# A change to a kernel

A Trainium2 kernel in raw Bass. Each change is traced through the code before it is run; then its result is given, and at the end why.

## The kernel

This version passes the check below. Parts that the changes do not touch are left out, as marked.

~~~python
from contextlib import ExitStack
import concourse.bass as bass
from concourse import mybir
F32 = mybir.dt.float32
F32R = mybir.dt.float32r
U32 = mybir.dt.uint32
ALU = mybir.AluOpType
ACT = mybir.ActivationFunctionType
AX_X = mybir.AxisListType.X
P = 128
LN_EPS, QK_EPS, RMS_EPS = 1e-5, 1e-8, 1e-6
GELU_CUBIC = 0.044715
GELU_SCALE = 0.7978845608028654
STAGE_SLOT = {
    "norm_x": 0, "latents_t": 1, "cross_scores": 2, "gelu_t": 3, "cross_out": 4,
    "norm_1": 5, "qkv": 6, "head_norm": 8, "scores": 8, "probs": 9, "values": 10, "project": 11,
    "norm_2": 12, "tokens_t": 13, "route": 14, "weights_t": 15,
}
SLOT_STRIDE = 2
FFN_START = 16
FFN_PER_SLOT = 3
SPLIT_START = 12
SPLITS_PER_SLOT = 2
RING = 4
SPLIT = 2
def bass_perceiver_block(nc, x, ctx_rows, ctx_cols, wqkv, bqkv, head_w, wo, bo, gate_w, rms_w, w12_d, w3,
                         ident, score_bias, batch_head_mask, value_mask, expert_ids, out):
    N, D = x.shape
    NB, S = ctx_cols.shape[1], ctx_cols.shape[2]
    T = N // NB
    BT = P // T
    NT = N // P
    SC = S // P
    NKV = value_mask.shape[1]
    KV = wqkv.shape[1] - D >> 1
    HD = KV // NKV
    QK = D + KV
    E = gate_w.shape[1]
    CHUNKS = w12_d.shape[2] // P
    DE = w12_d.shape[2] // E
    HALF = 2 * P
    TPH = HALF // P
    HALVES = N // HALF
    YW = KV + NKV
    plan = [(STAGE_SLOT[s] + SLOT_STRIDE * q, q, n, s) for q in range(NT) for n, s in enumerate(STAGE_SLOT)]
    for i in range(HALVES * CHUNKS):
        first = FFN_START + i // FFN_PER_SLOT
        plan.append((max(first, STAGE_SLOT["weights_t"] + 1 + SLOT_STRIDE * (TPH * (i // CHUNKS + 1) - 1)), NT, i, "expert"))
    for i in range(CHUNKS // SPLIT):
        plan.append((SPLIT_START + i // SPLITS_PER_SLOT, NT + 1, i, "split"))
    plan = [(s, n if s in ("expert", "split") else q) for _, q, n, s in sorted(plan)]
    BANKS = [
        {"cross_scores": "act_done", "scores": "pre_done"},
        {"gelu_t": "actT_done", "probs": "probsT_done", "weights_t": "w_bcast_done"},
        {"latents_t": "xnT0_done", "norm_1": "xn1T_rep_done", "tokens_t": "yT_hi_done"},
        {"cross_out": "x1_done", "qkv": "v_biased", "values": "y_heads_done", "project": "x2_done",
         "route": "logits_copied"},
    ]
    FREED_BY = {}
    for bank in BANKS:
        users = [(stage, q) for stage, q in plan if stage in bank]
        for (before, q0), user in zip(users, users[1:]):
            FREED_BY[user] = bank[before], (2 if before == "weights_t" else 1) * (q0 + 1)
    with ExitStack() as stack:
        def sb(name, shape, dt=F32):
            return stack.enter_context(nc.sbuf_tensor(name, shape, dt))
        def pb(name):
            return stack.enter_context(nc.psum_tensor(name, [P, 512], F32))
        def sem(name):
            return stack.enter_context(nc.semaphore(name))
# ... lines 71 to 73 left out
        wqkv_sb = sb("wqkv_sb", [P, QK + KV])
        bqkv_sb = sb("bqkv_sb", [P, QK + KV])
        head_sb = sb("head_sb", [P, QK])
# ... lines 77 to 81 left out
        w_bcast = ctx_c[:, 0:E, :]
        w3_sb = ctx_r[:, 0:2 * BT, :, :].rearrange("p b c d -> p (b c) d")[:, 0:CHUNKS, :]
        ident_sb = sb("ident_sb", [P, P])
        bias_sb = sb("bias_sb", [P, NKV, T])
        bh_mask = sb("bh_mask", [P, BT * NKV])
        v_mask = sb("v_mask", [P, NKV])
# ... lines 88 to 94 left out
        minus_half = sb("minus_half", [P, D // HD + NKV])
        xn = sb("xn", [P, 3, NT, D])
        xnT = sb("xnT", [P, 3, NT, P])
        xn1T_rep = sb("xn1T_rep", [P, 2, BT, NKV, T])
        gelu_rows = sb("gelu_rows", [P, 2, S])
        actT = sb("actT", [P, 2, SC, P])
        x1 = sb("x1", [P, NT, D])
        qk = sb("qk", [P, NT, QK])
        qk_sq = sb("qk_sq", [P, 2, QK])
        qk_ms = sb("qk_ms", [P, NT, QK // HD])
        qk_rs = sb("qk_rs", [P, NT, QK // HD])
        v_biased = sb("v_biased", [P, 2, BT, KV])
        v_all = sb("v_all", [P, NT, BT, YW])
        qkT = sb("qkT", [P, NT, QK])
        k_blocks = sb("k_blocks", [P, 2, BT * NKV, T])
        pre = sb("pre", [P, 2, BT * NKV, T])
        row_max = sb("row_max", [P, NT, BT * NKV])
        probs = sb("probs", [P, 2, BT * NKV, T])
# ... lines 113 to 129 left out
        w_first = sb("w_first", [P, NT, E])
        w_second = sb("w_second", [P, NT, E])
        w_full = sb("w_full", [P, NT, E])
        logit_sb = sb("logit_sb", [P, NT, E])
        ffn_t = sb("ffn_t", [P, 2, HALF])
        ffn_u = sb("ffn_u", [P, 2, HALF])
        ffn_v = sb("ffn_v", [P, 3, HALF])
        ffn_h = sb("ffn_h", [P, 3, HALF])
        combT = sb("combT", [P, HALVES, HALF])
        row_ps = pb("row_ps")
        wide_ps = pb("wide_ps")
        small_ps = pb("small_ps")
        outs_ps = pb("outs_ps")
        expert_ps = [pb(f"expert_ps{i}") for i in range(3)]
        comb_ps = pb("comb_ps")
        names = """x_in consts_in attn_in ffn_small_in w3_in
            minus_half_set
            stats0_done stats1_done stats2_done mean0_done mean1_done mean2_done var0_done var1_done var2_done
            rstd0_done rstd1_done rstd2_done xn0_done xn1_done xn2_done xnT0_ps xnT1_ps xnT0_done xnT1_done xn1T_rep_done
            h_done sq_done cubic_done th_done act_done actT_ps actT_done cross_done x1_done
            x1b_done head_w_done sums_set qkv_done qk_done qk_sq_done qk_sum_done qk_ms_done qk_rs_done
            v_biased v_done qk_scaled qk_ready qkT_done k_blocks_done s_done pre_done max_done centred_done
            probs_done probsT_ps probsT_done y_done inv_done y_heads_done yT_heads_done o_done x2_done
            rms_steps rms_done y_tok_done resid_done yT_ps yT_done yT_hi_done yT_lo_done
            logits_done logits_copied top_done top_id_done top_idf_done diff_done exp_done denom_done
            p1_done p2_done w_first_done w_second_done w_full_done w_ps w_bcast_done
            w_hi_done w_lo_done gates_ps tanh_done u_done expert_read h_piece_done h_whole_done down_done
            combT_done out_ps out_ready stored""".split()
        s = {n: sem(n) for n in names}
        w12_in = [sem(f"w12_in{n}") for n in range(RING)]
        ctx_in = [sem(f"ctx_in{q}") for q in range(NT)]
        block = stack.enter_context(nc.Block())
        def batches(q):
            return slice(BT * q, BT * q + BT)
        def tile(q):
            return slice(P * q, P * q + P)
        def half(h):
            return slice(HALF * h, HALF * h + HALF)
        def experts_of(c):
            at, found = 0, []
            while at < P:
                e = (c * P + at) // DE
                n = min((e + 1) * DE - c * P, P) - at
                n = min(n, {0: P, 64: 64}.get(at, 32))
                found.append((e, at, n))
                at += n
            return found
        PIECES = []
# ... lines 178 to 181 left out
        def h_ready(eng, i):
            whole, pieces = PIECES[i]
            if len(experts_of(i % CHUNKS)) == 1:
                eng.wait_ge(s["h_whole_done"], whole)
            else:
                eng.wait_ge(s["h_piece_done"], pieces)
        @block.sync
        def _(sp):
            sp.dma_start(x_sb[:], x.rearrange("(q p) d -> p q d", p=P)).then_inc(s["x_in"], 16)
            sp.dma_start(ident_sb[:], ident).then_inc(s["consts_in"], 16)
            for q in range(NT):
                sp.dma_start(ctx_c[:, batches(q), :], ctx_cols[:, batches(q), :]).then_inc(ctx_in[q], 16)
                sp.dma_start(ctx_r[:, batches(q), :, :], ctx_rows[:, batches(q), :, :]).then_inc(ctx_in[q], 16)
                if q == 0:
                    sp.dma_start(wqkv_sb[:], wqkv).then_inc(s["attn_in"], 16)
                    sp.dma_start(bqkv_sb[:], bqkv.partition_broadcast(P)).then_inc(s["attn_in"], 16)
                    sp.dma_start(head_sb[:], head_w.partition_broadcast(P)).then_inc(s["attn_in"], 16)
                    sp.dma_start(wo_sb[:], wo).then_inc(s["attn_in"], 16)
                    sp.dma_start(bo_sb[:], bo.partition_broadcast(P)).then_inc(s["attn_in"], 16)
                    sp.dma_start(bias_sb[:], score_bias).then_inc(s["attn_in"], 16)
                    sp.dma_start(bh_mask[:], batch_head_mask).then_inc(s["attn_in"], 16)
                    sp.dma_start(v_mask[:], value_mask).then_inc(s["attn_in"], 16)
                    sp.dma_start(gate_sb[:], gate_w).then_inc(s["ffn_small_in"], 16)
                    sp.dma_start(rms_sb[:], rms_w.partition_broadcast(P)).then_inc(s["ffn_small_in"], 16)
                    sp.dma_start(ids_sb[:], expert_ids.partition_broadcast(P)).then_inc(s["ffn_small_in"], 16)
            for n in range(CHUNKS // SPLIT):
                if n >= RING:
                    sp.wait_ge(s["w_lo_done"], n - RING + 1)
                sp.dma_start(w12[:, n % RING, :, :], w12_d[:, :, n * SPLIT * P:(n + 1) * SPLIT * P]).then_inc(w12_in[n % RING], 16)
                if n == RING - 1:
                    sp.wait_ge(s["cross_done"], 2)
                    sp.dma_start(w3_sb, w3).then_inc(s["w3_in"], 16)
            out_v = out.rearrange("(q p) d -> q p d", p=P)
            for q in range(NT):
                sp.wait_ge(s["out_ready"], q + 1)
                sp.dma_start(out_v[q], resid[:, q, :]).then_inc(s["stored"], 16)
            sp.wait_ge(s["stored"], 16 * NT)
        ATTN_IN, FFN_SMALL_IN = 16 * 8, 16 * 3
        @block.tensor
        def _(pe):
            pe.wait_ge(s["consts_in"], 16)
            def bank_free(stage, q):
                if (stage, q) in FREED_BY:
                    signal, count = FREED_BY[stage, q]
                    pe.wait_ge(s[signal], count)
            def transpose_rows(q, src, src_ready, done, stage):
                pe.wait_ge(src_ready, q + 1)
                bank_free(stage, q)
                pe.transpose(small_ps[:, 0:P], src, ident_sb[:]).then_inc(done, 1)
            def down(i):
                h, c = divmod(i, CHUNKS)
                h_ready(pe, i)
                if i == 0:
                    pe.wait_ge(s["w3_in"], 16)
                if c == 0 and h:
                    pe.wait_ge(s["combT_done"], h)
                pe.matmul(comb_ps[:, 0:HALF], w3_sb[:, c, :], ffn_h[:, i % 3, :],
                          start=(c == 0), stop=(c == CHUNKS - 1)).then_inc(s["down_done"], 1)
            for stage, q in plan:
                if stage == "latents_t":
                    transpose_rows(q, xn[:, 0, q, :], s["xn0_done"], s["xnT0_ps"], stage)
                elif stage == "cross_scores":
# ... lines 244 to 267 left out
                elif stage == "qkv":
                    pe.wait_ge(s["xnT1_done"], q + 1)
                    pe.wait_ge(s["attn_in"], ATTN_IN)
                    bank_free(stage, q)
                    pe.matmul(outs_ps[:, 0:QK], xnT[:, 1, q, :], wqkv_sb[:, 0:QK], start=True, stop=True)
                    pe.wait_ge(s["xn1T_rep_done"], q + 1)
                    for j in range(BT):
                        rows = xn1T_rep[:, q % 2, j, :, :].rearrange("p g t -> p (g t)")
                        mm = pe.matmul(outs_ps[:, QK + KV * j:QK + KV * j + KV], rows, wqkv_sb[:, QK:QK + KV],
                                       start=True, stop=True)
                    mm.then_inc(s["qkv_done"], 1)
                elif stage == "scores":
                    pe.wait_ge(s["k_blocks_done"], q + 1)
                    bank_free(stage, q)
                    pe.matmul(row_ps[:, :], qkT[:, q, 0:D], k_blocks[:, q % 2, :, :].rearrange("p a t -> p (a t)"),
# ... lines 283 to 304 left out
                elif stage == "route":
                    pe.wait_ge(s["yT_done"], q + 1)
                    pe.wait_ge(s["ffn_small_in"], FFN_SMALL_IN)
                    bank_free(stage, q)
                    pe.matmul(outs_ps[:, 0:E], yT[:, tile(q)], gate_sb[:], start=True, stop=True).then_inc(s["logits_done"], 1)
                elif stage == "weights_t":
                    pe.wait_ge(s["w_full_done"], q + 1)
                    for part in range(2):
                        if part == 0:
                            bank_free(stage, q)
                        else:
                            pe.wait_ge(s["w_bcast_done"], 2 * q + 1)
                        for k in range(E // 2):
                            e = part * (E // 2) + k
                            mm = pe.matmul(wide_ps[:, P * k:P * k + P], w_full[:, q, e:e + 1].broadcast_to([P, P]),
                                           ident_sb[:], start=True, stop=True)
                        mm.then_inc(s["w_ps"], 1)
                elif stage == "expert":
                    i = q
                    h, c = divmod(i, CHUNKS)
# ... lines 325 to 342 left out
            for q in range(NT):
# ... lines 344 to 349 left out
                pe.transpose(bank[:, 0:P], combT[:, q // TPH, P * (q % TPH):P * (q % TPH) + P],
                             ident_sb[:]).then_inc(s["out_ps"], 1)
        @block.scalar
        def _(act):
            for stage, q in plan:
                if stage == "latents_t":
                    act.wait_ge(s["xnT0_ps"], q + 1)
                    act.activation(xnT[:, 0, q, :], small_ps[:, 0:P], ACT.Copy).then_inc(s["xnT0_done"], 1)
                elif stage == "cross_scores":
                    act.wait_ge(s["h_done"], q + 1)
                    if q >= 2:
                        act.wait_ge(s["actT_ps"], q - 1)
                    act.activation(gelu_rows[:, q % 2, :], row_ps[:, :], ACT.Square).then_inc(s["sq_done"], 1)
                    act.wait_ge(s["cubic_done"], q + 1)
                    act.activation(gelu_rows[:, q % 2, :], gelu_rows[:, q % 2, :], ACT.Tanh,
                                   scale=GELU_SCALE * GELU_CUBIC).then_inc(s["th_done"], 1)
                elif stage == "gelu_t":
                    act.wait_ge(s["actT_ps"], q + 1)
# ... lines 368 to 371 left out
                elif stage == "norm_1":
                    act.wait_ge(s["xnT1_ps"], q + 1)
                    act.activation(xnT[:, 1, q, :], small_ps[:, 0:P], ACT.Copy).then_inc(s["xnT1_done"], 1)
                    if q >= 2:
                        act.wait_ge(s["qkv_done"], q - 1)
                    act.activation(xn1T_rep[:, q % 2, :, :, :],
                                   small_ps[:, 0:P].rearrange("p (b t) -> p b t", t=T).unsqueeze(2).broadcast_to([P, BT, NKV, T]),
                                   ACT.Copy).then_inc(s["xn1T_rep_done"], 1)
                elif stage == "scores":
                    act.wait_ge(s["centred_done"], q + 1)
                    if q >= 2:
                        act.wait_ge(s["probsT_ps"], q - 1)
# ... lines 384 to 393 left out
                    act.activation(yT_hi[:, tile(q)], small_ps[:, 0:P], ACT.Copy).then_inc(s["yT_hi_done"], 1)
                elif stage == "route":
                    act.wait_ge(s["diff_done"], q + 1)
                    act.activation(ratio[:, q:q + 1], diff[:, q:q + 1], ACT.Exp).then_inc(s["exp_done"], 1)
                elif stage == "weights_t":
                    for part in range(2):
                        e = part * (E // 2)
                        act.wait_ge(s["w_ps"], 2 * q + part + 1)
                        act.wait_ge(s["h_done"], 2)
                        act.activation(w_bcast[:, e:e + E // 2, tile(q)],
                                       wide_ps[:, :].rearrange("p (e t) -> p e t", t=P), ACT.Copy,
                                       scale=0.5).then_inc(s["w_bcast_done"], 1)
                elif stage == "split":
                    cols = slice(q * SPLIT * P, (q + 1) * SPLIT * P)
                    act.wait_ge(w12_in[q % RING], 16 * (q // RING + 1))
                    act.activation(w12_hi[:, :, cols], w12[:, q % RING, :, :], ACT.Copy).then_inc(s["w_hi_done"], 1)
                elif stage == "expert":
# ... lines 411 to 416 left out
                    h, c = divmod(i, CHUNKS)
                    if h and c == 1:
                        act.wait_ge(s["down_done"], CHUNKS * h)
                        act.activation(combT[:, h - 1, :], comb_ps[:, 0:HALF], ACT.Copy).then_inc(s["combT_done"], 1)
            act.wait_ge(s["down_done"], CHUNKS * HALVES)
            act.activation(combT[:, HALVES - 1, :], comb_ps[:, 0:HALF], ACT.Copy).then_inc(s["combT_done"], 1)
        @block.gpsimd
        def _(pool):
            pool.memset(minus_half[:], -0.5).then_inc(s["minus_half_set"], 1)
            pool.wait_ge(s["minus_half_set"], 1)
            def rsqrt_var(k, q):
                pool.wait_ge(s[f"var{k}_done"], q + 1)
                pool.tensor_tensor(rstd[:, k, q:q + 1], var_eps[:, k, q:q + 1], minus_half[:, 0:1],
                                   ALU.pow).then_inc(s[f"rstd{k}_done"], 1)
            for stage, q in plan:
                if stage == "norm_x":
                    rsqrt_var(0, q)
                elif stage == "cross_out":
                    rsqrt_var(1, q)
                    pool.wait_ge(s["x1_done"], q + 1)
                    pool.wait_ge(s["attn_in"], ATTN_IN)
                    pool.tensor_tensor(x1b[:, q, :], x1[:, q, :], bo_sb[:], ALU.add).then_inc(s["x1b_done"], 1)
                elif stage == "qkv":
                    pool.wait_ge(s["qk_ms_done"], q + 1)
                    pool.tensor_tensor(qk_rs[:, q, :], qk_ms[:, q, :], minus_half[:, 0:QK // HD],
                                       ALU.pow).then_inc(s["qk_rs_done"], 1)
                elif stage == "project":
                    rsqrt_var(2, q)
                    r, v, m = rstd[:, 2, q:q + 1], mean_var[:, 2, q, 1:2], [rms[:, q, k:k + 1] for k in range(4)]
                    pool.wait_ge(s["rstd2_done"], q + 1)
                    pool.tensor_tensor(m[0], r, r, ALU.mult).then_inc(s["rms_steps"], 1)
                    pool.wait_ge(s["rms_steps"], 3 * q + 1)
                    pool.tensor_tensor(m[1], m[0], v, ALU.mult).then_inc(s["rms_steps"], 1)
                    pool.wait_ge(s["rms_steps"], 3 * q + 2)
                    pool.tensor_scalar(m[2], m[1], RMS_EPS, None, ALU.add).then_inc(s["rms_steps"], 1)
                    pool.wait_ge(s["rms_steps"], 3 * q + 3)
                    pool.tensor_tensor(m[3], m[2], minus_half[:, 0:1], ALU.pow).then_inc(s["rms_done"], 1)
                elif stage == "norm_2":
                    pool.wait_ge(s["xn2_done"], q + 1)
                    pool.tensor_tensor(resid[:, q, :], x2[:, q, :], xn[:, 2, q, :], ALU.add).then_inc(s["resid_done"], 1)
                elif stage == "tokens_t":
                    pool.wait_ge(s["yT_hi_done"], q + 1)
                    pool.tensor_tensor(yT_lo[:, tile(q)], yT[:, tile(q)], yT_hi[:, tile(q)].bitcast(F32),
                                       ALU.subtract).then_inc(s["yT_lo_done"], 1)
                elif stage == "expert":
                    i = q
                    h, c = divmod(i, CHUNKS)
                    if len(experts_of(c)) > 1:
                        continue
                    pool.wait_ge(s["expert_read"], i + 1)
                    if c == 0:
                        pool.wait_ge(s["w_bcast_done"], 2 * TPH * (h + 1))
                    if i >= 3:
                        pool.wait_ge(s["down_done"], i - 2)
                    (e, _, _), = experts_of(c)
                    pool.tensor_tensor(ffn_h[:, i % 3, :], ffn_v[:, i % 3, :], w_bcast[:, e, half(h)],
                                       ALU.mult).then_inc(s["h_whole_done"], 1)
        @block.vector
        def _(dve):
            def row_stats(k, q, src):
                dve.bn_stats(stats[:, k, q, :], src).then_inc(s[f"stats{k}_done"], 1)
                dve.wait_ge(s[f"stats{k}_done"], q + 1)
                dve.bn_aggr(mean_var[:, k, q, :], stats[:, k, q, :]).then_inc(s[f"mean{k}_done"], 1)
                dve.wait_ge(s[f"mean{k}_done"], q + 1)
                dve.tensor_scalar(var_eps[:, k, q:q + 1], mean_var[:, k, q, 1:2], LN_EPS, None,
                                  ALU.add).then_inc(s[f"var{k}_done"], 1)
            def normalise(k, q, src):
                dve.wait_ge(s[f"rstd{k}_done"], q + 1)
                dve.tensor_scalar(xn[:, k, q, :], src, mean_var[:, k, q, 0:1], rstd[:, k, q:q + 1],
                                  ALU.subtract, ALU.mult).then_inc(s[f"xn{k}_done"], 1)
            dve.wait_ge(s["x_in"], 16)
            for stage, q in plan:
                if stage == "norm_x":
                    row_stats(0, q, x_sb[:, q, :])
                elif stage == "latents_t":
# ... lines 492 to 509 left out
                elif stage == "qkv":
                    if q == 0:
# ... lines 512 to 514 left out
                        dve.tensor_copy(v_all[:, :, :, KV:YW].rearrange("p q b g -> p (q b) g"),
                                        v_mask[:].unsqueeze(1).broadcast_to([P, NT * BT, NKV])).then_inc(s["sums_set"], 1)
                    dve.wait_ge(s["qkv_done"], q + 1)
                    dve.tensor_tensor(qk[:, q, :], outs_ps[:, 0:QK], bqkv_sb[:, 0:QK], ALU.add).then_inc(s["qk_done"], 1)
                    if q >= 2:
                        dve.wait_ge(s["v_done"], q - 1)
                    dve.tensor_tensor(v_biased[:, q % 2, :, :],
                                      outs_ps[:, QK:QK + BT * KV].rearrange("p (b v) -> p b v", v=KV),
                                      bqkv_sb[:, QK:QK + KV].unsqueeze(1).broadcast_to([P, BT, KV]),
                                      ALU.add).then_inc(s["v_biased"], 1)
                    dve.wait_ge(s["qk_done"], q + 1)
                    dve.tensor_tensor(qk_sq[:, q % 2, :], qk[:, q, :], qk[:, q, :], ALU.mult).then_inc(s["qk_sq_done"], 1)
                    dve.wait_ge(s["qk_sq_done"], q + 1)
                    dve.tensor_reduce(qk_ms[:, q, :], qk_sq[:, q % 2, :].rearrange("p (h d) -> p h d", d=HD),
                                      AX_X, ALU.add).then_inc(s["qk_sum_done"], 1)
                    dve.wait_ge(s["qk_sum_done"], q + 1)
                    dve.tensor_scalar(qk_ms[:, q, :], qk_ms[:, q, :], 1.0 / HD, QK_EPS, ALU.mult,
                                      ALU.add).then_inc(s["qk_ms_done"], 1)
                    dve.wait_ge(s["v_biased"], q + 1)
                    dve.wait_ge(s["sums_set"], 1)
                    dve.tensor_tensor(v_all[:, q, :, 0:KV].rearrange("p b (g d) -> p b g d", g=NKV),
                                      v_biased[:, q % 2, :, :].rearrange("p b (g d) -> p b g d", g=NKV),
                                      v_mask[:].unsqueeze(1).unsqueeze(3).broadcast_to([P, BT, NKV, HD]),
                                      ALU.mult).then_inc(s["v_done"], 1)
                elif stage == "head_norm":
                    dve.wait_ge(s["qk_rs_done"], q + 1)
                    dve.wait_ge(s["head_w_done"], 1)
                    heads = qk[:, q, :].rearrange("p (h d) -> p h d", d=HD)
                    dve.tensor_tensor(heads, heads, qk_rs[:, q, :].unsqueeze(2).broadcast_to([P, QK // HD, HD]),
                                      ALU.mult).then_inc(s["qk_scaled"], 1)
                    dve.wait_ge(s["qk_scaled"], q + 1)
                    dve.tensor_tensor(qk[:, q, :], qk[:, q, :], head_sb[:], ALU.mult).then_inc(s["qk_ready"], 1)
                    dve.wait_ge(s["qk_ready"], q + 1)
                    dve.transpose(qkT[:, q, :], qk[:, q, :]).then_inc(s["qkT_done"], 1)
                    dve.wait_ge(s["qkT_done"], q + 1)
                    if q >= 2:
                        dve.wait_ge(s["s_done"], q - 1)
                    dve.tensor_tensor(k_blocks[:, q % 2, :, :],
                                      qkT[:, q, D:QK].unsqueeze(1).broadcast_to([P, BT * NKV, T]),
                                      bh_mask[:].unsqueeze(2).broadcast_to([P, BT * NKV, T]),
                                      ALU.mult).then_inc(s["k_blocks_done"], 1)
                elif stage == "scores":
# ... lines 557 to 564 left out
                    dve.tensor_reduce(row_max[:, q, :], pre[:, q % 2, :, :], AX_X, ALU.max).then_inc(s["max_done"], 1)
                    dve.wait_ge(s["max_done"], q + 1)
                    dve.tensor_tensor(pre[:, q % 2, :, :], pre[:, q % 2, :, :],
                                      row_max[:, q, :].unsqueeze(2).broadcast_to([P, BT * NKV, T]),
                                      ALU.subtract).then_inc(s["centred_done"], 1)
                elif stage == "values":
                    y = outs_ps[:, 0:BT * YW].rearrange("p (b n) -> p b n", n=YW)
                    dve.wait_ge(s["y_done"], q + 1)
                    dve.reciprocal(inv_sum[:, q, :, :], y[:, :, KV:YW]).then_inc(s["inv_done"], 1)
                    dve.wait_ge(s["inv_done"], q + 1)
                    dve.tensor_tensor(y_heads[:, q, :, :].rearrange("p b (g d) -> p b g d", g=NKV),
# ... lines 576 to 583 left out
                    dve.tensor_tensor(x2[:, q, :], outs_ps[:, 0:D], x1b[:, q, :], ALU.add).then_inc(s["x2_done"], 1)
# ... lines 585 to 593 left out
                elif stage == "route":
                    one = slice(q, q + 1)
                    dve.wait_ge(s["logits_done"], q + 1)
                    dve.tensor_copy(logit_sb[:, q, :], outs_ps[:, 0:E]).then_inc(s["logits_copied"], 1)
# ... lines 598 to 601 left out
                    dve.max_index(top_id[:, q, :], top[:, q, :], logit_sb[:, q, :]).then_inc(s["top_id_done"], 1)
                    dve.wait_ge(s["top_id_done"], q + 1)
                    dve.tensor_copy(top_idf[:, q, :], top_id[:, q, 0:2]).then_inc(s["top_idf_done"], 1)
                    dve.wait_ge(s["exp_done"], q + 1)
                    dve.tensor_scalar(denom[:, one], ratio[:, one], 1.0, None, ALU.add).then_inc(s["denom_done"], 1)
                    dve.wait_ge(s["denom_done"], q + 1)
                    dve.reciprocal(p_first[:, one], denom[:, one]).then_inc(s["p1_done"], 1)
                    dve.wait_ge(s["p1_done"], q + 1)
                    dve.tensor_tensor(p_second[:, one], ratio[:, one], p_first[:, one], ALU.mult).then_inc(s["p2_done"], 1)
# ... lines 611 to 614 left out
                    dve.tensor_scalar(w_second[:, q, :], ids_sb[:], top_idf[:, q, 1:2], p_second[:, one],
                                      ALU.is_equal, ALU.mult).then_inc(s["w_second_done"], 1)
                    dve.wait_ge(s["w_first_done"], q + 1)
                    dve.wait_ge(s["w_second_done"], q + 1)
                    dve.tensor_tensor(w_full[:, q, :], w_first[:, q, :], w_second[:, q, :], ALU.add).then_inc(s["w_full_done"], 1)
                elif stage == "split":
                    cols = slice(q * SPLIT * P, (q + 1) * SPLIT * P)
                    dve.wait_ge(s["w_hi_done"], q + 1)
                    dve.tensor_tensor(w12_lo[:, :, cols], w12[:, q % RING, :, :], w12_hi[:, :, cols].bitcast(F32),
                                       ALU.subtract).then_inc(s["w_lo_done"], 1)
                elif stage == "expert":
# ... lines 626 to 634 left out
                    h, c = divmod(i, CHUNKS)
                    if len(experts_of(c)) > 1:
                        dve.wait_ge(s["expert_read"], i + 1)
                        dve.wait_ge(s["w_bcast_done"], 2 * TPH * (h + 1))
                        if i >= 3:
                            dve.wait_ge(s["down_done"], i - 2)
                        for e, at, n in experts_of(c):
# ... lines 642 to 648 left out
def kernel(x, ctx_1024, L0_attn_wq, L0_attn_bq, L0_attn_wkv, L0_attn_bkv, L0_attn_wo, L0_attn_bo,
# ... lines 650 to 654 left out
    NB, T, D = x.shape
    S = ctx.shape[1]
    HD = L0_attn_qn_w.shape[0]
    H = D // HD
    KV = L0_attn_wkv.shape[1] // 2
    NKV = KV // HD
    REP = H // NKV
    E, DE = L0_ffn_W1.shape[:2]
    BT = P // T
    f32 = np.float32
    def grouped(a):
        a = np.asarray(a)
        return a.reshape(a.shape[:-1] + (NKV, REP, HD)).swapaxes(-3, -2).reshape(a.shape)
    part = np.arange(P)
# ... lines 669 to 674 left out
    arrays = {
# ... lines 676 to 680 left out
        "head_w": np.concatenate([np.tile(np.asarray(L0_attn_qn_w), H), np.tile(np.asarray(L0_attn_kn_w), NKV)]),
# ... lines 682 to 695 left out
    args = [nc.dram_tensor(n, a.shape, F32, kind="ExternalInput").ap() for n, a in arrays.items()]
    args.append(nc.dram_tensor("out_0", (NB * T, D), F32, kind="ExternalOutput").ap())
# ... lines 698 to 701 left out
~~~

## The check

Each version is built for the chip and then run in the instruction-level simulator with its race detector on. The run must end, and the outputs must be finite and agree with the reference within bounds. A version can fail by a data race, a semaphore race, a deadlock, NaN or inf, wrong values, a read of memory that it has not written, or a refusal by the build. The simulator fills memory that was never written with NaN and refuses most reads of bytes that still belong to an earlier tile. The race detector takes semaphore waits and drains, with what follows from them, as order. Queue order serves between TensorE's matmuls and transposes, except in the row-tile case below; on another engine it does not order a compute instruction's write after an earlier compute instruction's read, whatever the distance. It also counts as data races, when nothing orders them, two engines on one PSUM bank and 32-partition quadrant, reads included; two matmuls from different row tiles of one tiling mode into one bank and quadrant; and two Pool instructions in which different Q7 cores both read or both write the same 16 partitions, the cores being counted from each operand's start partition. A wait on an engine's compute instruction covers its earlier compute instructions. Most reads of SBUF or PSUM bytes last written under another tensor's name are refused, padding included.

## Change 1, to the kernel above

~~~diff
--- before.py
+++ after.py
@@ -12,11 +12,18 @@
 GELU_CUBIC = 0.044715
 GELU_SCALE = 0.7978845608028654
 STAGE_SLOT = {
-    "norm_x": 0, "latents_t": 1, "cross_scores": 2, "gelu_t": 3, "cross_out": 4,
-    "norm_1": 5, "qkv": 6, "head_norm": 8, "scores": 8, "probs": 9, "values": 10, "project": 11,
-    "norm_2": 12, "tokens_t": 13, "route": 14, "weights_t": 15,
+    "tensor": {"latents_t": 1, "cross_scores": 2, "gelu_t": 3, "cross_out": 4, "norm_1": 5, "qkv": 6, "scores": 8,
+               "probs": 9, "values": 10, "project": 11, "tokens_t": 13, "route": 14, "weights_t": 15},
+    "vector": {"norm_x": 0, "latents_t": 1, "cross_scores": 2, "gelu_t": 3, "cross_out": 4, "norm_1": 5, "qkv": 6,
+               "head_norm": 8, "scores": 8, "value_rows": 9, "values": 10, "project": 11, "norm_2": 12,
+               "route": 14, "route_weights": 14.5, "weights_t": 15},
+    "scalar": {"latents_t": 1, "cross_scores": 2, "gelu_tanh": 2.1, "gelu_t": 3, "norm_1": 5, "scores": 8, "probs": 9,
+               "tokens_t": 13, "route": 14},
+    "gpsimd": {"norm_x": 0, "cross_out": 4, "cross_bias": 4.1, "qkv": 6, "project": 11, "norm_2": 12, "tokens_t": 13},
+    "sync": {"values_copy": 7, "load_w3": 7.5, "weights_copy": 16},
 }
 SLOT_STRIDE = 2
+FFN_AFTER_TILE = 17
 FFN_START = 16
 FFN_PER_SLOT = 3
 SPLIT_START = 12
@@ -42,25 +49,27 @@
     TPH = HALF // P
     HALVES = N // HALF
     YW = KV + NKV
-    plan = [(STAGE_SLOT[s] + SLOT_STRIDE * q, q, n, s) for q in range(NT) for n, s in enumerate(STAGE_SLOT)]
-    for i in range(HALVES * CHUNKS):
-        first = FFN_START + i // FFN_PER_SLOT
-        plan.append((max(first, STAGE_SLOT["weights_t"] + 1 + SLOT_STRIDE * (TPH * (i // CHUNKS + 1) - 1)), NT, i, "expert"))
-    for i in range(CHUNKS // SPLIT):
-        plan.append((SPLIT_START + i // SPLITS_PER_SLOT, NT + 1, i, "split"))
-    plan = [(s, n if s in ("expert", "split") else q) for _, q, n, s in sorted(plan)]
+    def plan(engine):
+        work = [(slot + SLOT_STRIDE * q, 0, q, stage) for stage, slot in STAGE_SLOT[engine].items() for q in range(NT)]
+        for i in range(HALVES * CHUNKS):
+            last_tile = TPH * (i // CHUNKS + 1) - 1
+            slot = max(FFN_START + i / FFN_PER_SLOT, FFN_AFTER_TILE + SLOT_STRIDE * last_tile)
+            work.append((slot, 1, i, "expert"))
+        for i in range(CHUNKS // SPLIT):
+            work.append((SPLIT_START + i / SPLITS_PER_SLOT, 2, i, "split"))
+        return [(stage, n) for _, _, n, stage in sorted(work)]
     BANKS = [
         {"cross_scores": "act_done", "scores": "pre_done"},
-        {"gelu_t": "actT_done", "probs": "probsT_done", "weights_t": "w_bcast_done"},
-        {"latents_t": "xnT0_done", "norm_1": "xn1T_rep_done", "tokens_t": "yT_hi_done"},
-        {"cross_out": "x1_done", "qkv": "v_biased", "values": "y_heads_done", "project": "x2_done",
-         "route": "logits_copied"},
+        {"gelu_t": "actT_done", "probs": "probsT_done"},
+        {"latents_t": "xnT0_done", "norm_1": "xnT1_done", "tokens_t": "yT_hi_done"},
+        {"cross_out": "x1_done", "qkv": "qk_done", "values": "y_heads_done", "project": "x2_done",
+         "route": "logits_copied", "weights_t": "wT_done"},
     ]
     FREED_BY = {}
     for bank in BANKS:
-        users = [(stage, q) for stage, q in plan if stage in bank]
+        users = [(stage, q) for stage, q in plan("tensor") if stage in bank]
         for (before, q0), user in zip(users, users[1:]):
-            FREED_BY[user] = bank[before], (2 if before == "weights_t" else 1) * (q0 + 1)
+            FREED_BY[user] = bank[before], q0 + 1
     with ExitStack() as stack:
         def sb(name, shape, dt=F32):
             return stack.enter_context(nc.sbuf_tensor(name, shape, dt))
@@ -95,15 +104,14 @@
         minus_half = sb("minus_half", [P, D // HD + NKV])
         xn = sb("xn", [P, 3, NT, D])
         xnT = sb("xnT", [P, 3, NT, P])
-        xn1T_rep = sb("xn1T_rep", [P, 2, BT, NKV, T])
         gelu_rows = sb("gelu_rows", [P, 2, S])
         actT = sb("actT", [P, 2, SC, P])
         x1 = sb("x1", [P, NT, D])
-        qk = sb("qk", [P, NT, QK])
+        qk = sb("qk", [P, NT, QK + KV])
         qk_sq = sb("qk_sq", [P, 2, QK])
         qk_ms = sb("qk_ms", [P, NT, QK // HD])
         qk_rs = sb("qk_rs", [P, NT, QK // HD])
-        v_biased = sb("v_biased", [P, 2, BT, KV])
+        v_rep = sb("v_rep", [P, NT, BT, KV])
         v_all = sb("v_all", [P, NT, BT, YW])
         qkT = sb("qkT", [P, NT, QK])
         k_blocks = sb("k_blocks", [P, 2, BT * NKV, T])
@@ -130,6 +138,7 @@
         w_first = sb("w_first", [P, NT, E])
         w_second = sb("w_second", [P, NT, E])
         w_full = sb("w_full", [P, NT, E])
+        wT = sb("wT", [E, NT, P])
         logit_sb = sb("logit_sb", [P, NT, E])
         ffn_t = sb("ffn_t", [P, 2, HALF])
         ffn_u = sb("ffn_u", [P, 2, HALF])
@@ -145,19 +154,21 @@
         names = """x_in consts_in attn_in ffn_small_in w3_in
             minus_half_set
             stats0_done stats1_done stats2_done mean0_done mean1_done mean2_done var0_done var1_done var2_done
-            rstd0_done rstd1_done rstd2_done xn0_done xn1_done xn2_done xnT0_ps xnT1_ps xnT0_done xnT1_done xn1T_rep_done
+            rstd0_done rstd1_done rstd2_done xn0_done xn1_done xn2_done xnT0_ps xnT1_ps xnT0_done xnT1_done
             h_done sq_done cubic_done th_done act_done actT_ps actT_done cross_done x1_done
             x1b_done head_w_done sums_set qkv_done qk_done qk_sq_done qk_sum_done qk_ms_done qk_rs_done
-            v_biased v_done qk_scaled qk_ready qkT_done k_blocks_done s_done pre_done max_done centred_done
+            v_rep_in v_done qk_scaled qk_ready qkT_done k_blocks_done s_done pre_done max_done centred_done
             probs_done probsT_ps probsT_done y_done inv_done y_heads_done yT_heads_done o_done x2_done
             rms_steps rms_done y_tok_done resid_done yT_ps yT_done yT_hi_done yT_lo_done
             logits_done logits_copied top_done top_id_done top_idf_done diff_done exp_done denom_done
-            p1_done p2_done w_first_done w_second_done w_full_done w_ps w_bcast_done
+            p1_done p2_done w_first_done w_second_done w_full_done wT_ps wT_done w_stored w_bcast_in v_stored
             w_hi_done w_lo_done gates_ps tanh_done u_done expert_read h_piece_done h_whole_done down_done
             combT_done out_ps out_ready stored""".split()
         s = {n: sem(n) for n in names}
         w12_in = [sem(f"w12_in{n}") for n in range(RING)]
         ctx_in = [sem(f"ctx_in{q}") for q in range(NT)]
+        v_dram = nc.dram_tensor("v_dram", (NT, BT, T, KV), F32, kind="Internal").ap()
+        w_dram = nc.dram_tensor("w_dram", (NT, E, P), F32, kind="Internal").ap()
         block = stack.enter_context(nc.Block())
         def batches(q):
             return slice(BT * q, BT * q + BT)
@@ -204,13 +215,31 @@
                     sp.dma_start(gate_sb[:], gate_w).then_inc(s["ffn_small_in"], 16)
                     sp.dma_start(rms_sb[:], rms_w.partition_broadcast(P)).then_inc(s["ffn_small_in"], 16)
                     sp.dma_start(ids_sb[:], expert_ids.partition_broadcast(P)).then_inc(s["ffn_small_in"], 16)
-            for n in range(CHUNKS // SPLIT):
-                if n >= RING:
-                    sp.wait_ge(s["w_lo_done"], n - RING + 1)
+            def load_w12(n):
                 sp.dma_start(w12[:, n % RING, :, :], w12_d[:, :, n * SPLIT * P:(n + 1) * SPLIT * P]).then_inc(w12_in[n % RING], 16)
-                if n == RING - 1:
-                    sp.wait_ge(s["cross_done"], 2)
-                    sp.dma_start(w3_sb, w3).then_inc(s["w3_in"], 16)
+            for n in range(RING):
+                load_w12(n)
+            for stage, q in plan("sync"):
+                if stage == "values_copy":
+                    sp.wait_ge(s["qk_done"], q + 1)
+                    sp.dma_start(v_dram[q].rearrange("b t v -> (b t) v"), qk[:, q, QK:QK + KV]).then_inc(s["v_stored"], 16)
+                    sp.wait_ge(s["v_stored"], 16 * (q + 1))
+                    for g in range(NKV):
+                        sp.dma_start(v_rep[T * g:T * g + T, q, :, :],
+                                     v_dram[q].rearrange("b t v -> t b v")).then_inc(s["v_rep_in"], 16)
+                elif stage == "load_w3":
+                    if q == 0:
+                        sp.wait_ge(s["cross_done"], 2)
+                        sp.dma_start(w3_sb, w3).then_inc(s["w3_in"], 16)
+                elif stage == "split" and q + RING < CHUNKS // SPLIT:
+                    sp.wait_ge(s["w_lo_done"], q + 1)
+                    load_w12(q + RING)
+                elif stage == "weights_copy":
+                    sp.wait_ge(s["wT_done"], q + 1)
+                    sp.dma_start(w_dram[q], wT[:, q, :]).then_inc(s["w_stored"], 16)
+                    sp.wait_ge(s["w_stored"], 16 * (q + 1))
+                    sp.wait_ge(s["h_done"], 2)
+                    sp.dma_start(w_bcast[:, :, tile(q)], w_dram[q].partition_broadcast(P)).then_inc(s["w_bcast_in"], 16)
             out_v = out.rearrange("(q p) d -> q p d", p=P)
             for q in range(NT):
                 sp.wait_ge(s["out_ready"], q + 1)
@@ -237,7 +266,7 @@
                     pe.wait_ge(s["combT_done"], h)
                 pe.matmul(comb_ps[:, 0:HALF], w3_sb[:, c, :], ffn_h[:, i % 3, :],
                           start=(c == 0), stop=(c == CHUNKS - 1)).then_inc(s["down_done"], 1)
-            for stage, q in plan:
+            for stage, q in plan("tensor"):
                 if stage == "latents_t":
                     transpose_rows(q, xn[:, 0, q, :], s["xn0_done"], s["xnT0_ps"], stage)
                 elif stage == "cross_scores":
@@ -269,13 +298,8 @@
                     pe.wait_ge(s["xnT1_done"], q + 1)
                     pe.wait_ge(s["attn_in"], ATTN_IN)
                     bank_free(stage, q)
-                    pe.matmul(outs_ps[:, 0:QK], xnT[:, 1, q, :], wqkv_sb[:, 0:QK], start=True, stop=True)
-                    pe.wait_ge(s["xn1T_rep_done"], q + 1)
-                    for j in range(BT):
-                        rows = xn1T_rep[:, q % 2, j, :, :].rearrange("p g t -> p (g t)")
-                        mm = pe.matmul(outs_ps[:, QK + KV * j:QK + KV * j + KV], rows, wqkv_sb[:, QK:QK + KV],
-                                       start=True, stop=True)
-                    mm.then_inc(s["qkv_done"], 1)
+                    pe.matmul(outs_ps[:, 0:QK + KV], xnT[:, 1, q, :], wqkv_sb[:], start=True,
+                              stop=True).then_inc(s["qkv_done"], 1)
                 elif stage == "scores":
                     pe.wait_ge(s["k_blocks_done"], q + 1)
                     bank_free(stage, q)
@@ -309,16 +333,8 @@
                     pe.matmul(outs_ps[:, 0:E], yT[:, tile(q)], gate_sb[:], start=True, stop=True).then_inc(s["logits_done"], 1)
                 elif stage == "weights_t":
                     pe.wait_ge(s["w_full_done"], q + 1)
-                    for part in range(2):
-                        if part == 0:
-                            bank_free(stage, q)
-                        else:
-                            pe.wait_ge(s["w_bcast_done"], 2 * q + 1)
-                        for k in range(E // 2):
-                            e = part * (E // 2) + k
-                            mm = pe.matmul(wide_ps[:, P * k:P * k + P], w_full[:, q, e:e + 1].broadcast_to([P, P]),
-                                           ident_sb[:], start=True, stop=True)
-                        mm.then_inc(s["w_ps"], 1)
+                    bank_free(stage, q)
+                    pe.transpose(outs_ps[0:E, 0:P], w_full[:, q, :], ident_sb[:]).then_inc(s["wT_ps"], 1)
                 elif stage == "expert":
                     i = q
                     h, c = divmod(i, CHUNKS)
@@ -351,7 +367,7 @@
                              ident_sb[:]).then_inc(s["out_ps"], 1)
         @block.scalar
         def _(act):
-            for stage, q in plan:
+            for stage, q in plan("scalar"):
                 if stage == "latents_t":
                     act.wait_ge(s["xnT0_ps"], q + 1)
                     act.activation(xnT[:, 0, q, :], small_ps[:, 0:P], ACT.Copy).then_inc(s["xnT0_done"], 1)
@@ -360,6 +376,7 @@
                     if q >= 2:
                         act.wait_ge(s["actT_ps"], q - 1)
                     act.activation(gelu_rows[:, q % 2, :], row_ps[:, :], ACT.Square).then_inc(s["sq_done"], 1)
+                elif stage == "gelu_tanh":
                     act.wait_ge(s["cubic_done"], q + 1)
                     act.activation(gelu_rows[:, q % 2, :], gelu_rows[:, q % 2, :], ACT.Tanh,
                                    scale=GELU_SCALE * GELU_CUBIC).then_inc(s["th_done"], 1)
@@ -372,11 +389,6 @@
                 elif stage == "norm_1":
                     act.wait_ge(s["xnT1_ps"], q + 1)
                     act.activation(xnT[:, 1, q, :], small_ps[:, 0:P], ACT.Copy).then_inc(s["xnT1_done"], 1)
-                    if q >= 2:
-                        act.wait_ge(s["qkv_done"], q - 1)
-                    act.activation(xn1T_rep[:, q % 2, :, :, :],
-                                   small_ps[:, 0:P].rearrange("p (b t) -> p b t", t=T).unsqueeze(2).broadcast_to([P, BT, NKV, T]),
-                                   ACT.Copy).then_inc(s["xn1T_rep_done"], 1)
                 elif stage == "scores":
                     act.wait_ge(s["centred_done"], q + 1)
                     if q >= 2:
@@ -395,14 +407,6 @@
                 elif stage == "route":
                     act.wait_ge(s["diff_done"], q + 1)
                     act.activation(ratio[:, q:q + 1], diff[:, q:q + 1], ACT.Exp).then_inc(s["exp_done"], 1)
-                elif stage == "weights_t":
-                    for part in range(2):
-                        e = part * (E // 2)
-                        act.wait_ge(s["w_ps"], 2 * q + part + 1)
-                        act.wait_ge(s["h_done"], 2)
-                        act.activation(w_bcast[:, e:e + E // 2, tile(q)],
-                                       wide_ps[:, :].rearrange("p (e t) -> p e t", t=P), ACT.Copy,
-                                       scale=0.5).then_inc(s["w_bcast_done"], 1)
                 elif stage == "split":
                     cols = slice(q * SPLIT * P, (q + 1) * SPLIT * P)
                     act.wait_ge(w12_in[q % RING], 16 * (q // RING + 1))
@@ -417,9 +421,9 @@
                     h, c = divmod(i, CHUNKS)
                     if h and c == 1:
                         act.wait_ge(s["down_done"], CHUNKS * h)
-                        act.activation(combT[:, h - 1, :], comb_ps[:, 0:HALF], ACT.Copy).then_inc(s["combT_done"], 1)
+                        act.activation(combT[:, h - 1, :], comb_ps[:, 0:HALF], ACT.Copy, scale=0.5).then_inc(s["combT_done"], 1)
             act.wait_ge(s["down_done"], CHUNKS * HALVES)
-            act.activation(combT[:, HALVES - 1, :], comb_ps[:, 0:HALF], ACT.Copy).then_inc(s["combT_done"], 1)
+            act.activation(combT[:, HALVES - 1, :], comb_ps[:, 0:HALF], ACT.Copy, scale=0.5).then_inc(s["combT_done"], 1)
         @block.gpsimd
         def _(pool):
             pool.memset(minus_half[:], -0.5).then_inc(s["minus_half_set"], 1)
@@ -428,11 +432,12 @@
                 pool.wait_ge(s[f"var{k}_done"], q + 1)
                 pool.tensor_tensor(rstd[:, k, q:q + 1], var_eps[:, k, q:q + 1], minus_half[:, 0:1],
                                    ALU.pow).then_inc(s[f"rstd{k}_done"], 1)
-            for stage, q in plan:
+            for stage, q in plan("gpsimd"):
                 if stage == "norm_x":
                     rsqrt_var(0, q)
                 elif stage == "cross_out":
                     rsqrt_var(1, q)
+                elif stage == "cross_bias":
                     pool.wait_ge(s["x1_done"], q + 1)
                     pool.wait_ge(s["attn_in"], ATTN_IN)
                     pool.tensor_tensor(x1b[:, q, :], x1[:, q, :], bo_sb[:], ALU.add).then_inc(s["x1b_done"], 1)
@@ -465,7 +470,7 @@
                         continue
                     pool.wait_ge(s["expert_read"], i + 1)
                     if c == 0:
-                        pool.wait_ge(s["w_bcast_done"], 2 * TPH * (h + 1))
+                        pool.wait_ge(s["w_bcast_in"], 16 * TPH * (h + 1))
                     if i >= 3:
                         pool.wait_ge(s["down_done"], i - 2)
                     (e, _, _), = experts_of(c)
@@ -485,7 +490,7 @@
                 dve.tensor_scalar(xn[:, k, q, :], src, mean_var[:, k, q, 0:1], rstd[:, k, q:q + 1],
                                   ALU.subtract, ALU.mult).then_inc(s[f"xn{k}_done"], 1)
             dve.wait_ge(s["x_in"], 16)
-            for stage, q in plan:
+            for stage, q in plan("vector"):
                 if stage == "norm_x":
                     row_stats(0, q, x_sb[:, q, :])
                 elif stage == "latents_t":
@@ -515,37 +520,25 @@
                         dve.tensor_copy(v_all[:, :, :, KV:YW].rearrange("p q b g -> p (q b) g"),
                                         v_mask[:].unsqueeze(1).broadcast_to([P, NT * BT, NKV])).then_inc(s["sums_set"], 1)
                     dve.wait_ge(s["qkv_done"], q + 1)
-                    dve.tensor_tensor(qk[:, q, :], outs_ps[:, 0:QK], bqkv_sb[:, 0:QK], ALU.add).then_inc(s["qk_done"], 1)
-                    if q >= 2:
-                        dve.wait_ge(s["v_done"], q - 1)
-                    dve.tensor_tensor(v_biased[:, q % 2, :, :],
-                                      outs_ps[:, QK:QK + BT * KV].rearrange("p (b v) -> p b v", v=KV),
-                                      bqkv_sb[:, QK:QK + KV].unsqueeze(1).broadcast_to([P, BT, KV]),
-                                      ALU.add).then_inc(s["v_biased"], 1)
+                    dve.tensor_tensor(qk[:, q, :], outs_ps[:, 0:QK + KV], bqkv_sb[:], ALU.add).then_inc(s["qk_done"], 1)
                     dve.wait_ge(s["qk_done"], q + 1)
-                    dve.tensor_tensor(qk_sq[:, q % 2, :], qk[:, q, :], qk[:, q, :], ALU.mult).then_inc(s["qk_sq_done"], 1)
+                    dve.tensor_tensor(qk_sq[:, q % 2, :], qk[:, q, 0:QK], qk[:, q, 0:QK], ALU.mult).then_inc(s["qk_sq_done"], 1)
                     dve.wait_ge(s["qk_sq_done"], q + 1)
                     dve.tensor_reduce(qk_ms[:, q, :], qk_sq[:, q % 2, :].rearrange("p (h d) -> p h d", d=HD),
                                       AX_X, ALU.add).then_inc(s["qk_sum_done"], 1)
                     dve.wait_ge(s["qk_sum_done"], q + 1)
                     dve.tensor_scalar(qk_ms[:, q, :], qk_ms[:, q, :], 1.0 / HD, QK_EPS, ALU.mult,
                                       ALU.add).then_inc(s["qk_ms_done"], 1)
-                    dve.wait_ge(s["v_biased"], q + 1)
-                    dve.wait_ge(s["sums_set"], 1)
-                    dve.tensor_tensor(v_all[:, q, :, 0:KV].rearrange("p b (g d) -> p b g d", g=NKV),
-                                      v_biased[:, q % 2, :, :].rearrange("p b (g d) -> p b g d", g=NKV),
-                                      v_mask[:].unsqueeze(1).unsqueeze(3).broadcast_to([P, BT, NKV, HD]),
-                                      ALU.mult).then_inc(s["v_done"], 1)
                 elif stage == "head_norm":
                     dve.wait_ge(s["qk_rs_done"], q + 1)
                     dve.wait_ge(s["head_w_done"], 1)
-                    heads = qk[:, q, :].rearrange("p (h d) -> p h d", d=HD)
+                    heads = qk[:, q, 0:QK].rearrange("p (h d) -> p h d", d=HD)
                     dve.tensor_tensor(heads, heads, qk_rs[:, q, :].unsqueeze(2).broadcast_to([P, QK // HD, HD]),
                                       ALU.mult).then_inc(s["qk_scaled"], 1)
                     dve.wait_ge(s["qk_scaled"], q + 1)
-                    dve.tensor_tensor(qk[:, q, :], qk[:, q, :], head_sb[:], ALU.mult).then_inc(s["qk_ready"], 1)
+                    dve.tensor_tensor(qk[:, q, 0:QK], qk[:, q, 0:QK], head_sb[:], ALU.mult).then_inc(s["qk_ready"], 1)
                     dve.wait_ge(s["qk_ready"], q + 1)
-                    dve.transpose(qkT[:, q, :], qk[:, q, :]).then_inc(s["qkT_done"], 1)
+                    dve.transpose(qkT[:, q, :], qk[:, q, 0:QK]).then_inc(s["qkT_done"], 1)
                     dve.wait_ge(s["qkT_done"], q + 1)
                     if q >= 2:
                         dve.wait_ge(s["s_done"], q - 1)
@@ -567,6 +560,13 @@
                     dve.tensor_tensor(pre[:, q % 2, :, :], pre[:, q % 2, :, :],
                                       row_max[:, q, :].unsqueeze(2).broadcast_to([P, BT * NKV, T]),
                                       ALU.subtract).then_inc(s["centred_done"], 1)
+                elif stage == "value_rows":
+                    dve.wait_ge(s["v_rep_in"], 16 * NKV * (q + 1))
+                    dve.wait_ge(s["sums_set"], 1)
+                    dve.tensor_tensor(v_all[:, q, :, 0:KV].rearrange("p b (g d) -> p b g d", g=NKV),
+                                      v_rep[:, q, :, :].rearrange("p b (g d) -> p b g d", g=NKV),
+                                      v_mask[:].unsqueeze(1).unsqueeze(3).broadcast_to([P, BT, NKV, HD]),
+                                      ALU.mult).then_inc(s["v_done"], 1)
                 elif stage == "values":
                     y = outs_ps[:, 0:BT * YW].rearrange("p (b n) -> p b n", n=YW)
                     dve.wait_ge(s["y_done"], q + 1)
@@ -602,6 +602,8 @@
                     dve.max_index(top_id[:, q, :], top[:, q, :], logit_sb[:, q, :]).then_inc(s["top_id_done"], 1)
                     dve.wait_ge(s["top_id_done"], q + 1)
                     dve.tensor_copy(top_idf[:, q, :], top_id[:, q, 0:2]).then_inc(s["top_idf_done"], 1)
+                elif stage == "route_weights":
+                    one = slice(q, q + 1)
                     dve.wait_ge(s["exp_done"], q + 1)
                     dve.tensor_scalar(denom[:, one], ratio[:, one], 1.0, None, ALU.add).then_inc(s["denom_done"], 1)
                     dve.wait_ge(s["denom_done"], q + 1)
@@ -617,6 +619,9 @@
                     dve.wait_ge(s["w_first_done"], q + 1)
                     dve.wait_ge(s["w_second_done"], q + 1)
                     dve.tensor_tensor(w_full[:, q, :], w_first[:, q, :], w_second[:, q, :], ALU.add).then_inc(s["w_full_done"], 1)
+                elif stage == "weights_t":
+                    dve.wait_ge(s["wT_ps"], q + 1)
+                    dve.tensor_copy(wT[:, q, :], outs_ps[0:E, 0:P]).then_inc(s["wT_done"], 1)
                 elif stage == "split":
                     cols = slice(q * SPLIT * P, (q + 1) * SPLIT * P)
                     dve.wait_ge(s["w_hi_done"], q + 1)
@@ -635,7 +640,7 @@
                     h, c = divmod(i, CHUNKS)
                     if len(experts_of(c)) > 1:
                         dve.wait_ge(s["expert_read"], i + 1)
-                        dve.wait_ge(s["w_bcast_done"], 2 * TPH * (h + 1))
+                        dve.wait_ge(s["w_bcast_in"], 16 * TPH * (h + 1))
                         if i >= 3:
                             dve.wait_ge(s["down_done"], i - 2)
                         for e, at, n in experts_of(c):
~~~

### Trace

1. The hunks in diff order.
 - `STAGE_SLOT` becomes one table per engine, with SP included.
 - `plan` becomes `plan(engine)`; expert and split slots turn fractional.
 - `BANKS`: `weights_t` moves from the wide bank to the `outs_ps` bank; `norm_1` is freed by `xnT1_done`, `qkv` by `qk_done`.
 - Buffers: `xn1T_rep` and `v_biased` go; `qk` widens to QK+KV; `v_rep` and `wT` come.
 - Semaphores: `v_rep_in`, `v_stored`, `wT_ps`, `wT_done`, `w_stored`, `w_bcast_in` are new. DRAM scratch `v_dram` and `w_dram` is new.
 - SP: a plan loop with `values_copy`, `load_w3`, `split`, `weights_copy`.
 - PE: one QKV matmul, and one transpose of `w_full`.
 - ACT: `gelu_tanh` split off, the broadcast copies removed, `scale=0.5` on both `combT` copies.
 - Pool: `cross_bias` split off, and the wait on `w_bcast_in`.
 - DVE: one bias add, `value_rows`, `route_weights`, `weights_t`, and the wait on `w_bcast_in`.

2. Sizes. In the old code `wide_ps` of 512 columns was viewed as `(e t)` with t=P for E/2 experts, so E=8. `row_ps` holds BT·NKV·T = 128·NKV = 512, so NKV=4. The old V matmul's rows `(g t)` fill 128 partitions, so T=32 and BT=4. `qkT[:, q, D:QK]` broadcasts to a last dimension of T, so KV=32; D=128 gives QK=160. `w_bcast` is `ctx_c[:, 0:8, :]`, so NB≥8 and NT≥2. The `q >= 2` branches suggest NT=4; NT is not printed.

3. QKV matmul. `outs_ps[:, 0:QK + KV]` is 192 fp32 columns in one 2 KiB bank. `bqkv_sb` is [P, 192] and `qk[:, q, :]` is [P, 192], so the add matches. DVE reads one PSUM input and one SBUF input, which is legal. The bank's only reader is that add, so freeing on `qk_done` covers it. Shapes close.

4. Value layout. Old: partition `(g t)`, column `(b, v)` = v of batch b, token t. New: `v_dram[q]` is written as `(b t) v`, then `v_rep[T*g:T*g+T, q, :, :]` takes `t b v`. For g=3 that is partitions 96..127. All 128 partitions are written before DVE reads them, if its wait holds. The values are the same.

5. DRAM round trip. Is the read of `v_dram` ordered after its write? SP issues the write, waits `v_stored` for 16·(q+1), then issues the reads. Only one store is ever in flight on `v_stored`, since the next comes after the wait. `w_stored` works the same way. Both are closed by those waits.

6. Routing transpose. `outs_ps[0:E, 0:P]` from `w_full[:, q, :]` [128, 8] gives [8, 128]. DVE copies it to `wT[:, q, :]`, which has E partitions. `FREED_BY` puts `wT_done` in front of the bank's next user. `w_dram[q].partition_broadcast(P)` is [P, 8, 128], matching `w_bcast[:, :, tile(q)]`. The overlaid `ctx_c` batches 0..7 belong to tiles 0 and 1; `sp.wait_ge(s["h_done"], 2)` keeps the guard the ACT copy had. The lines that increment `h_done` are left out.

7. The factor 0.5. It moves from `w_bcast` to both `combT` copies, downstream of a linear matmul. Both the loop copy and the last copy carry it. The result is equal up to rounding.

8. Deadlock. Could SP block something it waits for?
 - SP runs `values_copy`(0) at slot 7, `load_w3` at 7.5, `values_copy`(1) at 9, then 11 and 13. Splits start at 12.
 - `values_copy`(1) needs DVE `qkv`(1), slot 8. DVE's first wait that depends on SP's plan loop is `value_rows`(0), slot 9, needing slot 7 of SP.
 - SP's split 0 at 12 waits `w_lo_done` 1 from DVE's split at 12; before it DVE has `value_rows`(1) at 11, needing SP slot 9.
 - SP's `weights_copy`(0) at 16 needs `wT_done` from DVE slot 15; `route_weights`(0) at 14.5 needs ACT slot 14, which needs DVE slot 14.
 - Experts of half 0 start at max(16+i/3, 19), after `weights_copy`(1) at 18.
 Every printed wait points to a lower slot, or to an earlier engine within one slot. No cycle is seen.

9. `v_rep_in`. Each tile's four DMAs add 16 each, 64 per tile. DVE waits `dve.wait_ge(s["v_rep_in"], 16 * NKV * (q + 1))`: 64 for tile 0, 128 for tile 1. Can tile 1's DMAs be in flight at the wait for 64?
 - SP issues tile 1's group after `qk_done` ≥ 2 and `v_stored` ≥ 32. It never waits on `v_rep_in` or `v_done`.
 - DVE's sorted order at slot 8 begins with `head_norm`(0), `scores`(0), `qkv`(1). `value_rows`(0) has slot 9. So `qk_done` reaches 2 before DVE arrives at the wait for 64.
 - SP can therefore store tile 1, wait for that store, and issue its four replications with no order after tile 0's four, and none after DVE's wait.

10. Does anything else order the two groups? Both go out on SP. The Trainium skill's DMA page says completion is not FIFO per issuing engine, that each of the k ≤ 16 engines posts its own +1, and that two DMAs in flight on one semaphore let a wait pass before the earlier one has fully landed. Here the outer dimension is 32 partitions, so k=16. Sixteen engines with four increments each make 64. A fast engine may add four more from tile 1 while a slow one has posted none for tile 0, so 64 is reached with part of `v_rep[:, 0]` unwritten. The `v_stored` wait covers the store only; it says nothing of tile 0's replications. The wait of 64 can be met by different increments.

11. Contrast with the neighbouring semaphores. `ctx_in[q]` is one semaphore per tile. `w12_in[n % RING]` is one per ring slot, with the reload behind `w_lo_done`. `attn_in` and `ffn_small_in` are waited on at their printed totals. None of those leaves a later group in flight under a lower threshold, so `v_rep_in` is a new situation.

12. `w_bcast_in` likewise. Consumers wait 16·TPH·(h+1): 32 for h=0. With NT=4, SP issues `weights_copy`(2) after `wT_done` ≥ 3, `w_stored` ≥ 48 and `h_done`, none of which follows the wait for 32 or the landing of tiles 0 and 1. DVE's `weights_t`(2) has slot 19, the same as the first half-0 expert, and sorts ahead of it, so the third broadcast may be in flight. The same defect, met later, and dependent on NT.

13. Remaining places. `gelu_tanh` at 2.1 follows DVE's `cross_scores` at 2. `cross_bias` at 4.1 waits `x1_done`. Pool's new waits touch no PSUM. `head_norm` writes `qk` columns 0:160 while the DMA reads 160:192, which is disjoint. `load_w3` keeps its `cross_done` guard. These close.

14. Weighing. Layout, values, banks and wait order hold on the printed lines. The first fault to be met is `v_rep_in` at `value_rows`(0): two unordered DMA groups on one counter, with a threshold that either can help reach; `w_bcast_in` repeats it. The forecast is a semaphore race, with doubt only on whether the detector counts DMAs of one queue as ordered.

Verdict before the run: it fails with a semaphore race (chance of passing: 17 in 100).

### Result

The version failed with a semaphore race.

~~~text
SemaphoreRace: Pool (I-1202) waits for semaphore $186 w_bcast_in >= 32, which can be met by SP (I-125) (incremented it to 16), SP (I-130) (incremented it to 32) and also by SP (I-130) (incremented it to 32), SP (I-135) (incremented it to 48): on hardware the wait may pass after either.
~~~

## Trying a fix

Step 12 found this fault. The two increments that reach 32 are I-125 and I-130, tiles 0 and 1; I-135 is tile 2, able to stand in for one of them. Each half needs its own counter. Step 9 shows the same slip on `v_rep_in`, mended per tile.

~~~diff
--- before.py
+++ after.py
@@ -158,9 +158,9 @@
             h_done sq_done cubic_done th_done act_done actT_ps actT_done cross_done x1_done
             x1b_done head_w_done sums_set qkv_done qk_done qk_sq_done qk_sum_done qk_ms_done qk_rs_done
-            v_rep_in v_done qk_scaled qk_ready qkT_done k_blocks_done s_done pre_done max_done centred_done
+            v_done qk_scaled qk_ready qkT_done k_blocks_done s_done pre_done max_done centred_done
             probs_done probsT_ps probsT_done y_done inv_done y_heads_done yT_heads_done o_done x2_done
             rms_steps rms_done y_tok_done resid_done yT_ps yT_done yT_hi_done yT_lo_done
             logits_done logits_copied top_done top_id_done top_idf_done diff_done exp_done denom_done
-            p1_done p2_done w_first_done w_second_done w_full_done wT_ps wT_done w_stored w_bcast_in v_stored
+            p1_done p2_done w_first_done w_second_done w_full_done wT_ps wT_done w_stored v_stored
             w_hi_done w_lo_done gates_ps tanh_done u_done expert_read h_piece_done h_whole_done down_done
             combT_done out_ps out_ready stored""".split()
@@ -168,4 +168,6 @@
         w12_in = [sem(f"w12_in{n}") for n in range(RING)]
         ctx_in = [sem(f"ctx_in{q}") for q in range(NT)]
+        v_rep_in = [sem(f"v_rep_in{q}") for q in range(NT)]
+        w_bcast_in = [sem(f"w_bcast_in{h}") for h in range(HALVES)]
         v_dram = nc.dram_tensor("v_dram", (NT, BT, T, KV), F32, kind="Internal").ap()
         w_dram = nc.dram_tensor("w_dram", (NT, E, P), F32, kind="Internal").ap()
@@ -227,5 +229,5 @@
                     for g in range(NKV):
                         sp.dma_start(v_rep[T * g:T * g + T, q, :, :],
-                                     v_dram[q].rearrange("b t v -> t b v")).then_inc(s["v_rep_in"], 16)
+                                     v_dram[q].rearrange("b t v -> t b v")).then_inc(v_rep_in[q], 16)
                 elif stage == "load_w3":
                     if q == 0:
@@ -240,5 +242,5 @@
                     sp.wait_ge(s["w_stored"], 16 * (q + 1))
                     sp.wait_ge(s["h_done"], 2)
-                    sp.dma_start(w_bcast[:, :, tile(q)], w_dram[q].partition_broadcast(P)).then_inc(s["w_bcast_in"], 16)
+                    sp.dma_start(w_bcast[:, :, tile(q)], w_dram[q].partition_broadcast(P)).then_inc(w_bcast_in[q // TPH], 16)
             out_v = out.rearrange("(q p) d -> q p d", p=P)
             for q in range(NT):
@@ -471,5 +473,5 @@
                     pool.wait_ge(s["expert_read"], i + 1)
                     if c == 0:
-                        pool.wait_ge(s["w_bcast_in"], 16 * TPH * (h + 1))
+                        pool.wait_ge(w_bcast_in[h], 16 * TPH)
                     if i >= 3:
                         pool.wait_ge(s["down_done"], i - 2)
@@ -562,5 +564,5 @@
                                       ALU.subtract).then_inc(s["centred_done"], 1)
                 elif stage == "value_rows":
-                    dve.wait_ge(s["v_rep_in"], 16 * NKV * (q + 1))
+                    dve.wait_ge(v_rep_in[q], 16 * NKV)
                     dve.wait_ge(s["sums_set"], 1)
                     dve.tensor_tensor(v_all[:, q, :, 0:KV].rearrange("p b (g d) -> p b g d", g=NKV),
@@ -641,5 +643,5 @@
                     if len(experts_of(c)) > 1:
                         dve.wait_ge(s["expert_read"], i + 1)
-                        dve.wait_ge(s["w_bcast_in"], 16 * TPH * (h + 1))
+                        dve.wait_ge(w_bcast_in[h], 16 * TPH)
                         if i >= 3:
                             dve.wait_ge(s["down_done"], i - 2)
~~~

Every wait on a split counter now asks for its full total: 16 times `TPH` for a half, 16 times `NKV` for a tile, so no uncounted increment exists. Each half reads only its own two tiles of `w_bcast`. The added semaphores are few beside the 256 on the core, of which some are reserved. The remaining risk is a second fault hidden behind the first, in the reordered stages or left-out lines; the printed waits show none, so a pass is likely. Chance of passing: 86 in 100.

The patched version passed the check.

The run confirms that splitting both counters satisfies the check; it does not show that `v_rep_in` was at fault, and nothing was run on a chip. The patch cures the `w_bcast_in` fault, adds no order between broadcasts and gives up no overlap. "Step 9 shows the same slip" is not borne out: tile 1's store already orders tile 0's replications, so that hunk may be unneeded.

## Why change 1 failed

The Trainium skill's DMA page decides it: a DMA's increments come from up to 16 independent engines. `w_stored` does not close the gap: `wT` has 8 partitions, so its store covers 8 engines, while a broadcast uses 16. A chip could be harmed (not run): Pool or DVE could multiply by weights not yet landed. Before the change, `w_bcast_done` counted ACT compute instructions, not DMAs.

The trace in hindsight. Step 12 reached the reported semaphore, but the trace ranked it second.

Step 14, "The first fault to be met is `v_rep_in`", is not borne out: the message names `w_bcast_in` on Pool.

Step 10, "it says nothing of tile 0's replications", is false by the DMA page. Tile 1's store spans 128 rows, so k=16, and its strongly ordered increment lands on every engine after that engine's earlier writes. Step 9's "with no order after tile 0's four" and step 10's slow engine that "has posted none for tile 0" fall by the same rule, and so does step 14's "two unordered DMA groups" for `v_rep_in`. Whether the checker credits this, the message does not say; the patched version splits `v_rep_in` too, so its pass does not settle it.

Step 12, "none of which follows", is too wide: by the same rule `w_stored` covers 8 of the 16 engines.

NT=4 was a guess; increments to 48 show at least three broadcasts.

To carry over. When DMAs increment a semaphore that is waited on below its final total, check whether a later one can be issued before the wait passes. If it can, its increments must be ordered after the counted ones, so check for a wait of the issuing engine on those or, where they used all 16 engines, whether a DMA of the same queue waited for in between covers all 16.
